# A change to a kernel

A Trainium2 kernel in raw Bass. Each change is traced through the code before it is run; then its result is given, and at the end why.

## The inputs

From the reference program:

~~~python
kernel_name = 'mk_xattn_ffn_d4_seqx_r8_967a18'
~~~

The reference program's inputs, by name, type and shape:

~~~text
x: float32 [32, 128, 128]
ctx_1024: float32 [32, 128, 128]
mask_SxS2_bk1: bool [128, 128]
L0_xattn_Wq: float32 [128, 128]
L0_xattn_bq: float32 [128]
L0_xattn_Wk: float32 [128, 128]
L0_xattn_bk: float32 [128]
L0_xattn_Wv: float32 [128, 128]
L0_xattn_bv: float32 [128]
L0_xattn_Wo: float32 [128, 128]
L0_xattn_bo: float32 [128]
L0_ffn_gate_w: float32 [8, 128]
L0_ffn_wg: float32 [8, 64, 128]
L0_ffn_wu: float32 [8, 64, 128]
L0_ffn_wd: float32 [8, 128, 64]
L0_ffn_sg: float32 [64, 128]
L0_ffn_su: float32 [64, 128]
L0_ffn_sd: float32 [128, 64]
L1_xattn_Wq: float32 [128, 128]
L1_xattn_Wk: float32 [128, 128]
L1_xattn_Wv: float32 [128, 128]
L1_xattn_bq: float32 [128]
L1_xattn_bk: float32 [128]
L1_xattn_bv: float32 [128]
L1_xattn_Wo: float32 [128, 128]
L1_xattn_bo: float32 [128]
L1_ffn_gate_w: float32 [128, 8]
L1_ffn_w1: float32 [8, 128, 512]
L1_ffn_b1: float32 [8, 512]
L1_ffn_w2: float32 [8, 512, 128]
L1_ffn_b2: float32 [8, 128]
L2_xattn_wq: float32 [128, 128]
L2_xattn_bq: float32 [128]
L2_xattn_wk: float32 [128, 128]
L2_xattn_bk: float32 [128]
L2_xattn_wv: float32 [128, 128]
L2_xattn_bv: float32 [128]
L2_xattn_wo: float32 [128, 128]
L2_xattn_bo: float32 [128]
L2_ffn_router_indices: int32 [256, 2]
L2_ffn_routing_weights: float32 [256, 8]
L2_ffn_gate_up_proj: float32 [8, 128, 256]
L2_ffn_gate_up_proj_bias: float32 [8, 256]
L2_ffn_down_proj: float32 [8, 128, 128]
L2_ffn_down_proj_bias: float32 [8, 128]
L3_xattn_Wq: float32 [128, 128]
L3_xattn_bq: float32 [128]
L3_xattn_Wk: float32 [128, 128]
L3_xattn_bk: float32 [128]
L3_xattn_Wv: float32 [128, 128]
L3_xattn_bv: float32 [128]
L3_xattn_Wo: float32 [128, 128]
L3_xattn_bo: float32 [128]
L3_ffn_gate_w: float32 [128, 64]
L3_ffn_shared_gate_w: float32 [128, 1]
L3_ffn_shared_gate_up_w: float32 [128, 512]
L3_ffn_shared_down_w: float32 [256, 128]
L3_ffn_expert_gate_up_w: float32 [64, 128, 128]
L3_ffn_expert_down_w: float32 [64, 64, 128]
~~~

## The kernel

This version passes the check below. Parts that the changes do not touch are left out, as marked.

~~~python
from contextlib import ExitStack
import numpy as np
import concourse.bass as bass
from concourse import mybir
F32 = mybir.dt.float32
BF16 = mybir.dt.bfloat16
I32 = mybir.dt.int32
U8 = mybir.dt.uint8
ALU = mybir.AluOpType
ACT = mybir.ActivationFunctionType
AX = mybir.AxisListType.X
P = 128
NT = 32
T = NT * P
GT = 4
GN = GT * P
NG = NT // GT
H, HD = 16, 8
# ... lines 19 to 22 left out
HALVES = 2
BLOCKS = NT // HALVES + 8
# ... lines 25 to 28 left out
def semaphores(nc, c, prefix, names):
    taken = [c.ctx.enter_context(nc.semaphore(f"{prefix}_{n}", num=c.next_semaphore + k))
             for k, n in enumerate(names.split())]
    c.next_semaphore += len(taken)
    return taken
# ... lines 34 to 47 left out
def ln_vector(nc, c, dve, sems):
    var_ready, root_ready, chain = sems
    nc.vector.tensor_scalar(c.veps[:], c.mv[:, :, 1], EPS, None, ALU.add).then_inc(var_ready, 1)
# ... lines 51 to 53 left out
    nc.vector.tensor_tensor(c.newt[:], c.rstd0[:], c.rstd0[:], ALU.mult).then_inc(chain, 1)
    dve.wait_ge(chain, 2)
    nc.vector.tensor_tensor(c.newt[:], c.newt[:], c.veps[:], ALU.mult).then_inc(chain, 1)
    dve.wait_ge(chain, 3)
    nc.vector.tensor_scalar(c.newt[:], c.newt[:], -0.5, 1.5, ALU.mult, ALU.add).then_inc(chain, 1)
    dve.wait_ge(chain, 4)
    nc.vector.tensor_tensor(c.rstd[:], c.newt[:], c.rstd0[:], ALU.mult).then_inc(chain, 1)
# ... lines 61 to 68 left out
def scratch(nc, ctx, prefix, shapes):
    for name, (shape, dt) in shapes.items():
        yield ctx.enter_context(nc.sbuf_tensor(f"{prefix}_{name}", shape, dt))
# ... lines 72 to 82 left out
        self.live = not isinstance(r, int) or 0 <= n < total
# ... lines 84 to 92 left out
def tokens(first, n=P):
    return slice(first * P, first * P + n)
def project(nc, c, layer, own):
    rope = layer == 3
    pre = f"p{layer}"
    ln = semaphores(nc, c, pre, "var root chain")
    (xn_ready, xt_psum, xt_ready, q_psum, k_psum, v_psum, q_ready, k_ready, v_ready, turned, expanded) = semaphores(
# ... lines 100 to 104 left out
    c.qT, c.kT, c.qbd, c.kbd = scratch(nc, own, f"h{layer}", dict(
        qT=([P, T], F32), kT=([P, T], F32), qbd=([P, 2, 4, GN], F32), kbd=([P, 2, 4, GN], F32)))
    with ExitStack() as inner, nc.Block() as block:
# ... lines 108 to 113 left out
        def _(dve):
            ln_vector(nc, c, dve, ln)
            def normalize(g):
                if g >= 2:
                    dve.wait_ge(xt_psum, g - 1)
                for j in range(GT):
                    t = g * GT + j
                    last = nc.vector.tensor_scalar(xn[:, g % 2, j, :], c.x[:, t, :], c.mv[:, t, 0:1],
                                                   c.rstd[:, t:t + 1], ALU.subtract, ALU.mult)
                last.then_inc(xn_ready, 1)
            def keys(g):
                dve.wait_ge(k_psum, g + 1)
                nc.vector.tensor_scalar(c.kT[:, cols(g)], k_bank[g % 2], bias[1], None, ALU.add).then_inc(k_ready, 1)
            def values(g):
                dve.wait_ge(v_psum, g + 1)
                nc.vector.tensor_tensor(
                    c.v[:, g * GT:(g + 1) * GT, :], v_bank[g % 2].rearrange("p (j f) -> p j f", j=GT),
                    c.brow[:, 2 * layer:2 * layer + 1, :].to_broadcast([P, GT, P]), ALU.add).then_inc(v_ready, 1)
            def turn(g, n):
                b = g % 2
                main, other = (bank.rearrange("p (j t) -> p j t", j=GT) for bank in (q_bank, k_bank)[n])
                cos, sin = (c.rope[:, k:k + 1, :].to_broadcast([P, GT, P]) for k in range(2))
# ... lines 136 to 138 left out
                nc.vector.scalar_tensor_tensor(rot[:, b, n, 0].rearrange("p (j t) -> p j t", j=GT), main, bias[n], cos,
                                               ALU.add, ALU.mult)
                nc.vector.scalar_tensor_tensor(rot[:, b, n, 1].rearrange("p (j t) -> p j t", j=GT), other,
                                               c.bcol[:, 8 + n:9 + n], sin, ALU.add, ALU.mult).then_inc(turned, 1)
            normalize(0)
            for g in range(NG):
                if g + 1 < NG:
                    normalize(g + 1)
                if rope:
                    turn(g, 1)
                    values(g)
                    turn(g, 0)
                else:
                    keys(g)
                    values(g)
        @block.scalar
        def _(act):
            ln_scalar(nc, c, act, ln)
            def transposed(g):
# ... lines 158 to 160 left out
                nc.scalar.activation(xnT[:, g % 2, :], xt_bank[g % 2], ACT.Identity).then_inc(xt_ready, 1)
            def queries(g):
                act.wait_ge(q_psum, g + 1)
                nc.scalar.activation(c.qT[:, cols(g)], q_bank[g % 2], ACT.Identity, bias=bias[0]).then_inc(q_ready, 1)
# ... lines 165 to 168 left out
            load_table(nc, c, ACT.Exp)
        @block.gpsimd
        def _(pool):
            def expand(g):
                pool.wait_ge(k_ready, g + 1)
                for j in range(4):
                    nc.gpsimd.tensor_scalar(c.kbd[:, g, j, :], c.kT[:, cols(g)], c.head_of[:, j:j + 1], 1.0,
                                            ALU.mult, ALU.mult)
                pool.wait_ge(q_ready, g + 1)
                for j in range(4):
                    last = nc.gpsimd.tensor_scalar(c.qbd[:, g, j, :], c.qT[:, cols(g)], c.head_of[:, j:j + 1], 1.0,
                                                   ALU.mult, ALU.mult)
                last.then_inc(expanded, 1)
            def combine(g, n):
                pool.wait_ge(turned, 2 * g + (2 - n))
                out, ready = ((c.qT, q_ready), (c.kT, k_ready))[n]
                nc.gpsimd.tensor_tensor(out[:, cols(g)], rot[:, g % 2, n, 0], rot[:, g % 2, n, 1], ALU.add).then_inc(ready, 1)
            for g in range(NG):
                if rope:
                    combine(g, 1)
                    combine(g, 0)
                if not rope and g in (1, 2):
                    expand(g - 1)
            if rope:
                expand(0)
                expand(1)
            pool.wait_ge(expanded, 2)
        @block.tensor
        def _(pe):
            if layer == 0:
                pe.wait_ge(c.context_in, 16)
            def project_into(banks, g, w, other, src, freed, ready):
                if rope:
                    if g:
                        pe.wait_ge(freed, 2 * g - other)
                    nc.tensor.matmul(banks[0], w, src, start=True, stop=True)
                    nc.tensor.matmul(banks[1], c.wrot[:, other, :], src, start=True, stop=True).then_inc(ready, 1)
                else:
                    if g >= 2:
                        pe.wait_ge(freed, g - 1)
                    nc.tensor.matmul(banks[g % 2], w, src, start=True, stop=True).then_inc(ready, 1)
            for g in range(NG):
                pe.wait_ge(xn_ready, g + 1)
                if g >= 2:
                    pe.wait_ge(xt_ready, g - 1)
                for j in range(GT):
                    last = nc.tensor.transpose(xt_bank[g % 2][:, j * P:(j + 1) * P], xn[:, g % 2, j, :], c.ident[:])
                last.then_inc(xt_psum, 1)
                project_into(k_bank, g, wk, 1, c.ctxT[:, cols(g)], turned if rope else k_ready, k_psum)
                if g >= 2:
                    pe.wait_ge(v_ready, g - 1)
                for j in range(GT):
                    last = nc.tensor.matmul(v_bank[g % 2][:, j * P:(j + 1) * P], c.ctxT[:, tokens(g * GT + j)], wv,
                                            start=True, stop=True)
                last.then_inc(v_psum, 1)
                pe.wait_ge(xt_ready, g + 1)
                project_into(q_bank, g, wq, 0, xnT[:, g % 2, :], turned if rope else q_ready, q_psum)
def attend(nc, c, layer, own):
    scale = 1.0 if layer == 0 else float(1 / np.sqrt(np.float32(HD)))
# ... lines 228 to 402 stand in the diff
                    if u >= 2:
                        dve.wait_ge(at_psum, u - 1)
# ... lines 405 to 450 stand in the diff
            m_heads = m.rearrange("p b (r j) -> p b r j", r=4)
            spread = c.parts.rearrange("p b (r e) -> p b r e", r=4)
# ... lines 453 to 459 stand in the diff
                pool.wait_ge(hi_ready, t + 1)
                nc.gpsimd.tensor_tensor(spread[:, t % 2, :, 4:8], m_heads[:, t % 2], spread[:, t % 2, :, 0:4],
                                        ALU.subtract).then_inc(parts_ready, 1)
            def spread_values(t):
# ... lines 464 to 470 stand in the diff
                    last = nc.gpsimd.tensor_copy(dst[:, :, odd, 16 * odd:16 * odd + HD], src[:, :, odd, :])
                last.then_inc(vx_ready, 1)
            def expand(g, k):
                if not 2 <= g < NG:
# ... lines 475 to 481 stand in the diff
                if k % 2 == 1:
                    last.then_inc(ready, 1)
            for i in range(NT + 2):
                parts(i - 1)
                spread_values(i - 2)
                expand(i // GT + 1, i % GT)
                if i % GT == 0 and i < NT:
                    part = slice(i, i + GT)
                    nc.gpsimd.tensor_tensor(c.x[:, part, :], c.x[:, part, :],
                                            c.brow[:, 2 * layer + 1:2 * layer + 2, :].to_broadcast([P, GT, P]),
                                            ALU.add).then_inc(bo_added, 1)
class Shared:
    def __init__(self, nc, c, w, own, half):
        pre = f"s3{half}"
        self.w, self.base = w, half * NT // 2
        (self.xt_ready, self.up_psum, self.gu_ready, self.h_ready, self.ht_psum, self.ht_ready, self.y_psum,
         self.yg_ready, self.x_ready) = semaphores(nc, c, pre, "xt up gu h htp ht y yg x")
        self.xt, self.g, self.u, self.h, self.hT, self.yg = scratch(nc, own, pre, dict(
            xt=([P, 2, P], F32), g=([P, 2, 2 * P], F32), u=([P, 2, 2 * P], F32), h=([P, 2, 2 * P], F32),
            hT=([P, 2, 2, P], F32), yg=([P, 2, P], F32)))
        self.up_bank, self.ht_bank, self.y_bank = [c.bank[5], c.bank[6]], c.bank[7], c.bank[4]
    def tile(self, i, r, lag=0):
        return Item(i - lag, r, 2, NT // 2)
    def run(self, engine, step, ahead=0):
        run_steps(engine, step, 4, 2, NT // 4 - 2 - ahead, NT // 2 + 3)
def shared_gpsimd(nc, c, s, pool):
    for sem in (s.xt_ready, s.h_ready, s.x_ready):
        pool.sem_inc(sem, 2)
    def stage(a):
        if a.live:
            pool.wait_ge(s.up_psum, free(a.t))
            nc.gpsimd.tensor_copy(s.xt[:, a.b, :], c.xT[:, bass.ds(a.items(P, s.base * P), P)]).then_inc(s.xt_ready, 1)
    def step(i, r):
        up, y = s.tile(i, r), s.tile(i, r, 3)
        if i == 0 and isinstance(r, int):
            stage(up)
        stage(s.tile(i, r, -1))
        if up.live:
            pool.wait_ge(s.gu_ready, done(up.t))
            pool.wait_ge(s.ht_psum, free(up.t))
            nc.gpsimd.tensor_tensor(s.h[:, up.b, :], s.g[:, up.b, :], s.u[:, up.b, :], ALU.mult).then_inc(s.h_ready, 1)
        if y.live:
            pool.wait_ge(s.yg_ready, done(y.t))
            t = y.items(1, s.base)
            nc.gpsimd.tensor_tensor(c.x[:, t, :], c.x[:, t, :], s.yg[:, y.b, :], ALU.add).then_inc(s.x_ready, 1)
    s.run(pool, step, ahead=1)
def shared_scalar(nc, c, s, act):
    for sem in (s.gu_ready, s.ht_ready, s.yg_ready):
        act.sem_inc(sem, 2)
    def step(i, r):
        up, ht, y = s.tile(i, r), s.tile(i, r, 2), s.tile(i, r, 3)
        if up.live:
# ... lines 534 to 536 left out
            nc.scalar.activation(s.u[:, up.b, :], s.up_bank[up.b][:, 2 * P:4 * P], ACT.Identity).then_inc(s.gu_ready, 1)
        if ht.live:
            act.wait_ge(s.ht_psum, done(ht.t))
            act.wait_ge(s.y_psum, free(ht.t))
            nc.scalar.activation(s.hT[:, ht.b].rearrange("p k t -> p (k t)"), s.ht_bank[:, 0:2 * P],
                                 ACT.Identity).then_inc(s.ht_ready, 1)
        if y.live:
            act.wait_ge(s.y_psum, done(y.t))
            act.wait_ge(s.x_ready, free(y.t))
            nc.scalar.activation(s.yg[:, y.b, :], s.y_bank[:, 0:P], ACT.Identity,
                                 scale=c.shared_gate[:, bass.ds(y.items(1, s.base), 1)]).then_inc(s.yg_ready, 1)
    s.run(act, step)
def shared_tensor(nc, c, s, pe):
    for sem in (s.up_psum, s.ht_psum, s.y_psum):
        pe.sem_inc(sem, 2)
    def step(i, r):
# ... lines 553 to 557 left out
        if ht.live:
            pe.wait_ge(s.h_ready, done(ht.t))
            pe.wait_ge(s.ht_ready, ht.items(1, 2))
            for k in range(2):
                last = nc.tensor.transpose(s.ht_bank[:, k * P:(k + 1) * P], s.h[:, ht.b, k * P:(k + 1) * P], c.ident[:])
            last.then_inc(s.ht_psum, 1)
        if y.live:
# ... lines 565 to 569 left out
            last.then_inc(s.y_psum, 1)
    s.run(pe, step)
def route(nc, c, layer, experts, top, loads, shared_weights=None):
    pre = f"r{layer}"
    ln = semaphores(nc, c, pre, "var root chain")
    (xn_ready, xt_psum, xt_ready, xt_kept, log_psum, log_ready, soft, exp_ready, gate_ready, gate_in) = semaphores(
        nc, c, pre, "xn xtp xt keep lp log soft exp shared gate")
    loaded, = semaphores(nc, c, pre, "loaded")
    table_out = semaphores(nc, c, pre, "out0 out1")
    E = loads[0][0].shape[-1]
    gate = loads[0][0]
    big, rows = layer == 3, layer == 1
    xt_bank, log_bank = [c.bank[n] for n in (0, 1)], [c.bank[n] for n in (2, 3)]
    with ExitStack() as own, nc.Block() as block:
        xn, xnT, logits, mx, tot = scratch(nc, own, pre, dict(
            xn=([P, 2, GT, P], F32), xnT=([P, 2, GN], F32), logits=([P, NT, E], F32), mx=([P, NT], F32),
# ... lines 586 to 592 left out
        scores = logits[:, :, 0:experts]
# ... lines 594 to 612 left out
        def _(pool):
            pool.sem_inc(xt_kept, 2)
            with pool.Fori(0, NG // 2) as it:
                for b in range(2):
                    g = it * 2 + b
                    if rows:
                        pool.wait_ge(xn_ready, done(g))
                        nc.gpsimd.tensor_copy(c.v[:, bass.ds(g * GT, GT), :], xn[:, b]).then_inc(xt_kept, 1)
# ... lines 621 to 627 left out
        def _(dve):
# ... lines 629 to 644 left out
            links = [0]
            def link(instruction):
                instruction.then_inc(soft, 1)
                links[0] += 1
                dve.wait_ge(soft, links[0])
# ... lines 650 to 653 left out
            dve.wait_ge(exp_ready, 1)
# ... lines 655 to 684 left out
        def _(act):
# ... lines 686 to 688 left out
            def step(i, r):
                a, m = Group(i, r, 0), Group(i, r, 1)
                if a.live:
# ... lines 692 to 695 left out
                    nc.scalar.activation(xnT[:, a.b, :], xt_bank[a.b], ACT.Identity).then_inc(xt_ready, 1)
                if m.live:
                    act.wait_ge(log_psum, done(m.t))
                    nc.scalar.activation(logits[:, bass.ds(m.items(GT), GT), :],
                                         log_bank[m.b][:, 0:GT * E].rearrange("p (j e) -> p j e", j=GT),
                                         ACT.Identity).then_inc(log_ready, 1)
# ... lines 702 to 707 left out
            nc.scalar.activation(scores, scores, ACT.Exp).then_inc(exp_ready, 1)
# ... lines 709 to 736 left out
def gated_mlp(nc, c, w):
    pre = "g0"
    (xt_ready, up_psum, silu_ready, h_ready, hw_ready, ht_psum, ht_ready, y_psum, x_ready, stats_ready, mv_ready,
     x_stored, zero_fill) = semaphores(nc, c, pre, "xt up silu h hw htp ht y x bn mv xst fill")
    chunks = 5
    LAG = dict(UP=0, HW=1, HT=2, Y=3, X=4)
    FIRST, U, LOOPS, LAST = 4, 2, 14, NT + LAG["X"]
# ... lines 744 to 746 left out
    with ExitStack() as own, nc.Block() as block:
        xt, act_g, h, hT, xs, stats, mvs = scratch(nc, own, pre, dict(
# ... lines 749 to 761 left out
        def _(pe):
            for s in (up_psum, ht_psum, y_psum):
                pe.sem_inc(s, 2)
            def step(i, r):
# ... lines 766 to 771 left out
                if ht.live:
# ... lines 773 to 776 left out
                    nc.tensor.transpose(hs_bank[0:64, 0:P], h[:, ht.b, 512:576], c.ident[:]).then_inc(ht_psum, 1)
                if y.live:
                    pe.wait_ge(ht_ready, done(y.t))
                    pe.wait_ge(x_ready, y.items(1, 2))
                    for k in range(chunks):
                        rows = slice(0, 64 if k == 4 else P)
                        last = nc.tensor.matmul(y_bank[:, 0:P], hT[rows, y.b, k, :], w["wd"][rows, k, :],
                                                start=k == 0, stop=k == chunks - 1)
                    last.then_inc(y_psum, 1)
# ... lines 786 to 791 left out
        def _(act):
            for s in (xt_ready, silu_ready, ht_ready):
                act.sem_inc(s, 2)
            def stage(a):
                if a.live:
                    act.wait_ge(up_psum, free(a.t))
                    nc.scalar.activation(xt[:, a.b, :], c.xT[:, bass.ds(a.t * P, P)], ACT.Identity).then_inc(xt_ready, 1)
            def step(i, r):
# ... lines 800 to 802 left out
                if ht.live:
                    act.wait_ge(ht_psum, done(ht.t))
                    act.wait_ge(y_psum, free(ht.t))
                    nc.scalar.activation(hT[:, ht.b, 0:4, :].rearrange("p k t -> p (k t)"), ht_bank[:, 0:4 * P],
                                         ACT.Identity)
                    nc.scalar.activation(hT[0:64, ht.b, 4, :], hs_bank[0:64, 0:P], ACT.Identity).then_inc(ht_ready, 1)
# ... lines 809 to 817 left out
        def _(dve):
            for s in (h_ready, x_ready):
                dve.sem_inc(s, 2)
            def step(i, r):
                up, xx = (Tile(i, r, LAG[k]) for k in ("UP", "X"))
                if xx.live:
                    dve.wait_ge(y_psum, done(xx.t))
                    dve.wait_ge(x_stored, free(xx.t))
                    nc.vector.tensor_tensor(xs[:, xx.b, :], c.x[:, xx.t, :], y_bank[:, 0:P], ALU.add).then_inc(x_ready, 1)
                    dve.wait_ge(x_ready, done(xx.t))
                    nc.vector.bn_stats(stats[:, xx.b, :], xs[:, xx.b, :]).then_inc(stats_ready, 1)
                    dve.wait_ge(stats_ready, xx.t + 1)
                if up.live:
# ... lines 831 to 834 left out
                    nc.vector.tensor_tensor(h[:, up.b, 512:576], act_g[:, up.b, 512:576], shared_bank[:, 64:128],
                                            ALU.mult).then_inc(h_ready, 1)
                if xx.live:
                    nc.vector.bn_aggr(mvs[:, xx.b, :], stats[:, xx.b, :]).then_inc(mv_ready, 1)
            run_steps(dve, step, FIRST, U, LOOPS, LAST)
        @block.gpsimd
        def _(pool):
            for s in (hw_ready, x_stored):
                pool.sem_inc(s, 2)
            def step(i, r):
                up, xx = (Tile(i, r, LAG[k]) for k in ("UP", "X"))
                if up.live:
# ... lines 847 to 849 left out
                    nc.gpsimd.tensor_tensor(cols, cols, gates, ALU.mult).then_inc(hw_ready, 1)
# ... lines 851 to 855 left out
def places(nc, c, d):
    EX, HT = 8, NT // HALVES
    loaded, made, counts_psum, links = semaphores(nc, c, "l1", "load made counts link")
    within, total = (c.bank[n][:, 0:NT * EX].rearrange("p (g j e) -> p g j e", g=HALVES, j=HT) for n in (0, 1))
    with ExitStack() as own, nc.Block() as block:
# ... lines 861 to 872 left out
        def _(pe):
# ... lines 874 to 876 left out
            nc.tensor.matmul(c.bank[1][:, 0:NT * EX], ones[:], flat, start=True, stop=True).then_inc(counts_psum, 1)
# ... lines 878 to 881 left out
        def _(dve):
            count = [0]
            def link(instruction):
                instruction.then_inc(links, 1)
                count[0] += 1
                dve.wait_ge(links, count[0])
# ... lines 888 to 935 left out
            NB = HALVES * BLOCKS
# ... lines 937 to 939 left out
def routed_gelu(nc, c, w):
    CH, XB = 4, 4
    HT, NB, FF = NT // HALVES, HALVES * BLOCKS, 512
    (xt_psum, xt_ready, h_psum, hb_ready, gelu_ready, ht_psum, ht_ready, y_psum, y_ready, added, stats_ready) = semaphores(
        nc, c, "e1", "xtp xt h hb gelu htp ht yp y add bn")
    placed = gpsimd_dma_semaphores(nc, c, "e1", "place0 place1")
    back = gpsimd_dma_semaphores(nc, c, "e1", " ".join(f"back{n}" for n in range(8)))
    block_in = semaphores(nc, c, "e1", "in0 in1 in2 in3")
    y_out = semaphores(nc, c, "e1", "out0 out1")
    xt_bank, h_bank, ht_bank, y_bank = ([c.bank[n], c.bank[n + 1]] for n in (0, 2, 4, 6))
    FIRST, U, LOOPS, LAST = 4, 4, NB // 4 - 1, NB + 6
    LAG = dict(X=0, UP=1, HT=3, Y=1 + PAIR_LAG, STORE=6)
# ... lines 952 to 954 left out
    with ExitStack() as own, nc.Block() as block:
        xb, xT, hb, h, hT, y, stats = scratch(nc, own, "e1", dict(
            xb=([P, XB, P], F32), xT=([P, 2, P], F32), hb=([P, 2, FF], F32), h=([P, 2, FF], F32),
            hT=([P, 2, CH, P], F32), y=([P, 2, P], F32), stats=([P, NT, 6], F32)))
        def rows(halves, a):
            half = a.n // BLOCKS
            return halves[half][bass.ds(a.items(P, -half * BLOCKS * P), P), :]
        @block.gpsimd
        def _(pool):
# ... lines 964 to 966 left out
            for half in range(HALVES):
                pool.wait_ge(placed[half], 16 * HT)
                for k in range(2):
                    pool.wait_ge(y_out[k], 16 * (half + 1) * BLOCKS // 2 + 16)
                for j in range(half * HT, (half + 1) * HT):
                    nc.gpsimd.indirect_dma_start(c.v[:, j, :], None, c.slots_y[half][:, :],
                                                 bass.IndirectOffsetOnAxis(ap=c.slot[:, j:j + 1], axis=0)
                                                 ).then_inc(back[j // TB], 16)
        @block.sync
        def _(sp):
            for s in y_out:
                sp.sem_inc(s, 16)
            def step(i, r):
                x, yy = Block(i, r), Block(i, r, LAG["STORE"])
                if x.live:
                    if x.n >= XB:
                        sp.wait_ge(xt_psum, x.items(1, -1))
                    sp.dma_start(xb[:, x.n % XB, :], rows(c.slots_x, x)).then_inc(block_in[x.n % XB], 16)
# ... lines 985 to 1106 left out
        routed_gelu(nc, c, dict(w1=w1, b1=b1, w2=w2, b2=b2))
def ffn2(nc, c, d):
    EX, TILES, LIMIT, ALPHA = 8, 2, 7.0, 1.702
# ... lines 1110 to 1112 left out
     inter_ready, y_psum, yb_ready, acc_ready, cw_links, stats_ready) = semaphores(
        nc, c, "e2", "load xn xtp xt h gate upc up sig glu inter y yb acc cw bn")
    h_bank, y_bank, xt_bank = [c.bank[0], c.bank[1]], [c.bank[2], c.bank[3]], c.bank[4]
    with ExitStack() as own, nc.Block() as block:
# ... lines 1117 to 1119 left out
        xn, xT, idx_f, picked, cw, gate, up, sig, glu, inter, yb, stats = scratch(nc, own, "e2", dict(
# ... lines 1121 to 1233 left out
def dispatch(nc, c, d, weights, w):
    HALF = T // 2
    ROUNDS = CAPACITY // 8
    (loaded, sel_psum, sel_read, searched, links, moved, twice, tok_psum, stored, weights_in) = semaphores(
        nc, c, "d3", "load sp sr search link moved twice tp stored win")
    tok_bank = c.bank[3]
    with ExitStack() as own, nc.Block() as block:
# ... lines 1241 to 1278 left out
        def _(dve):
# ... lines 1280 to 1313 left out
            for k in range(2):
                half = slice(k * 64, k * 64 + 64)
# ... lines 1316 to 1318 left out
def experts(nc, c, w):
    PAIRS, XB, AHEAD, I = 32, 8, 6, 64
# ... lines 1321 to 1326 left out
    FIRST, U, LOOPS, LAST = XB, XB, PAIRS // XB - 1, PAIRS + 3
    with ExitStack() as own, nc.Block() as block:
        rows, xT, silu, h, hT, ys = scratch(nc, own, "x3", dict(
            rows=([P, XB, P + 64], F32), xT=([P, 2, P], F32),
# ... lines 1331 to 1464 left out
def setup(nc, c, d):
    loaded, cleared, stats, zeroed, c.context_in = semaphores(nc, c, "su", "load clear stats zero context")
    with ExitStack() as own:
        before, within, ident_rows, umask, minus = scratch(nc, own, "su", dict(
            before=([P, 2, 4, P], F32), within=([P, 2, 4, 32], F32), ident_rows=([P, 4, P], F32),
# ... lines 1470 to 1516 left out
def build(nc, d, out, stages=range(8)):
    with ExitStack() as ctx:
# ... lines 1519 to 1521 left out
        def sb(name, shape, dt=F32):
            return ctx.enter_context(nc.sbuf_tensor(name, shape, dt))
        c.psum = ctx.enter_context(nc.psum_tensor("psum", [P, 8, 512], F32))
        c.bank = [c.psum[:, n, :] for n in range(8)]
# ... lines 1526 to 1533 left out
        c.ident = sb("ident_sb", [P, P])
        c.identb = sb("ident_bf", [P, P], BF16)
        c.causal = sb("causal_sb", [P, 2, P])
        c.mask = sb("mask_sb", [P, 2, 4, 4, P], BF16)
        c.ident_rows = sb("ident_rows", [P, 4, P], BF16)
        c.before = sb("before_sb", [P, 2, 4, P], BF16)
        c.within = sb("within_sb", [P, 2, 4, 32], BF16)
        c.minus = sb("minus_sb", [P, 4, P], BF16)
        c.head_of = sb("head_of", [P, 4])
        c.parts = sb("max_parts", [P, 2, P], BF16)
        c.mv = sb("mean_var", [P, NT, 2])
        c.stats0 = sb("stats0", [P, NT, 6])
        c.stats = sb("stats", [P, 2, 6])
# ... lines 1547 to 1553 left out
        c.vx = sb("v_x", [P, 2, H, 32])
# ... lines 1555 to 1559 left out
        for layer in range(4):
# ... lines 1561 to 1575 left out
def host_arrays(i):
    f = {}
    at = lambda n, k: np.asarray(i[f"L{n}_xattn_{k if n != 2 else k.lower()}"])
# ... lines 1579 to 1625 left out
    mask = np.asarray(i["mask_SxS2_bk1"]).view(np.uint8)
    f["umask"] = np.ascontiguousarray(np.tile(np.stack([mask, mask.T]).reshape(2, 4, 32, P).transpose(2, 0, 1, 3),
                                              (4, 1, 1, 1)))
    f["ident_rows"] = np.ascontiguousarray(np.tile(f["ident"].reshape(4, 32, P).transpose(1, 0, 2), (4, 1, 1)))
    block, place, row = np.arange(P) // 32, np.arange(P) % 32, np.arange(32)[:, None]
    before = np.zeros((32, 2, 4, P), np.float32)
# ... lines 1632 to 1636 left out
    within = np.stack([(col > row) | (row == 31), (col < row) | (row == 0)], 1).astype(np.float32)
    f["before"] = np.ascontiguousarray(np.tile(before, (4, 1, 1, 1)))
    f["within"] = np.ascontiguousarray(np.tile(np.repeat(within[:, :, None, :], 4, 2), (4, 1, 1, 1)))
# ... lines 1640 to 1657 left out
~~~

## The check

Each version is built for the chip and then run in the instruction-level simulator with its race detector on. The run must end, and the outputs must be finite and agree with the reference within bounds. A version can fail by a data race, a semaphore race, a deadlock, NaN or inf, wrong values, a read of memory that it has not written, or a refusal by the build. The simulator fills memory that was never written with NaN and refuses most reads of bytes that still belong to an earlier tile. The race detector takes semaphore waits and drains, with what follows from them, as order. Queue order serves between TensorE's matmuls and transposes, except in the row-tile case below; on another engine it does not order a compute instruction's write after an earlier compute instruction's read, whatever the distance. It also counts as data races, when nothing orders them, two engines on one PSUM bank and 32-partition quadrant, reads included; two matmuls from different row tiles of one tiling mode into one bank and quadrant; and two Pool instructions in which different Q7 cores both read or both write the same 16 partitions, the cores being counted from each operand's start partition. A wait on an engine's compute instruction covers its earlier compute instructions. Most reads of SBUF or PSUM bytes last written under another tensor's name are refused, padding included.

## Change 1, to the kernel above

~~~diff
--- before.py
+++ after.py
@@ -228,175 +228,145 @@
     causal, masked = layer == 0, layer in (0, 2)
     (keys_wide, queries_wide, scores, maxed, hi_ready, parts_ready, mt_psum, mt_ready, st_psum, exp_ready, vx_ready,
      pv_psum, pv_ready, back_psum, rd_ready, n_ready, at_psum, at_ready, y_psum, bo_added, x_ready,
-     stats_ready) = semaphores(
+     stats_ready, links) = semaphores(
         nc, c, f"a{layer}",
-        "kx qx s max hi parts mtp mt st exp vx pvp pv back rd n atp at y bo x bn")
+        "kx qx s max hi parts mtp mt st exp vx pvp pv back rd n atp at y bo x bn link")
     wo = c.wa[:, layer, 3, :]
-    units = [[c.bank[2 * u], c.bank[2 * u + 1]] for u in range(3)]
-    both_banks = [c.psum[:, 2 * u:2 * u + 2, :].rearrange("p b n -> p (b n)") for u in range(3)]
+    score_bank, turned_bank = c.bank[0:3], c.bank[3:6]
     pv = c.bank[6][:, 0:2 * P].rearrange("p (a q) -> p a q", a=2)
-    back = c.bank[6][:, 2 * P:4 * P]
-    at = c.bank[7][:, 0:P]
-    y = c.bank[7][:, P:2 * P]
-    mt_turned = c.bank[7][:, 2 * P:2 * P + P // 2].bitcast(BF16)
+    at = c.bank[6][:, 2 * P:3 * P]
+    mt_turned = c.bank[6][:, 3 * P:3 * P + P // 2].bitcast(BF16)
+    back = c.bank[7][:, 0:2 * P]
+    y = c.bank[7][:, 2 * P:3 * P]
     LAST = NT + 6
-    SCORES_0, TURNED_1, TURNED_0, SCORES_1 = range(4)
+    SCORE_ROWS, TURNED_ROWS = (0, 1, 2, 3), (2, 3, 0, 1)
     def live(t):
         return 0 <= t < NT
-    def unit(step, fill):
-        return (4 * step + fill) % 3
     def rows(r):
         return slice(32 * r, 32 * r + 32)
     def within(t):
         return slice(t % GT * P, t % GT * P + P)
     with nc.Block() as block:
-        pt, m, mt, pvs, rd, an, at_sb = scratch(nc, own, f"a{layer}", dict(
+        pt, m, mt, pvs, rd, an, at_sb, half_mean = scratch(nc, own, f"a{layer}", dict(
             pt=([P, 2, H, P], F32), m=([P, 2, H], F32), mt=([P, 2, P], BF16),
-            pvs=([P, 2, 2, P], F32), rd=([P, 2, H], F32), an=([P, 2, P], F32), at=([P, 2, P], F32)))
+            pvs=([P, 2, 2, P], F32), rd=([P, 2, H], F32), an=([P, 2, P], F32), at=([P, 2, P], F32),
+            hm=([P, 2, NT], F32)))
         @block.tensor
         def _(pe):
-            def score_heads(t, p, banks):
-                for n in range(2):
-                    r = rows(2 * p + n)
-                    last = nc.tensor.matmul(banks[n], c.qT[r, tokens(t)], c.kbd[r, t // GT % 2, :, within(t)],
-                                            start=True, stop=not masked)
-                return last
-            def turned_heads(t, p, banks):
-                for n in range(2):
-                    r = rows(2 * p + n)
-                    nc.tensor.matmul(banks[n], c.kT[r, tokens(t)], c.qbd[r, t // GT % 2, :, within(t)],
-                                     start=True, stop=False)
-            def masks(s, p, banks, side):
-                for n in range(2):
-                    r = rows(2 * p + n)
-                    if causal:
-                        last = nc.tensor.matmul(banks[n].rearrange("p (h k) -> p h k", h=4)[:, :, 32 * s:32 * s + 32],
-                                                c.before[r, side, s, :], c.within[r, side], start=False,
-                                                stop=side == 0 and s == 3)
-                    else:
-                        last = nc.tensor.matmul(banks[n], c.ident_rows[r, s, :],
-                                                c.mask[r, side, s].rearrange("p h k -> p (h k)"), start=False,
-                                                stop=side == 0 and s == 3)
-                return last
-            def less_max(t, j, p, banks):
-                for n in range(2):
-                    r = rows(2 * p + n)
-                    last = nc.tensor.matmul(banks[n][:, j * P:(j + 1) * P], c.minus[r, j, :], mt[r, t % 2, :],
-                                            start=False, stop=j == 3)
-                return last
-            def fill(i, ps, pt_, first):
-                s, st = i, i - 2
-                s_banks = units[unit(i, SCORES_0 if ps == 0 else SCORES_1)]
-                st_banks = units[unit(i, TURNED_1 if pt_ == 1 else TURNED_0)]
-                def do_scores():
-                    if ps == 0 and s % GT == 0 and s >= 2 * GT:
-                        pe.wait_ge(keys_wide, s // GT - 1)
-                    if ps == 0 and live(i - 3):
-                        pe.wait_ge(exp_ready, 2 * (i - 3) + 1)
-                    if ps == 1:
-                        pe.wait_ge(maxed, 2 * i + 1)
-                    return score_heads(s, ps, s_banks)
-                def do_turned():
-                    if st % GT == 0 and st >= 2 * GT:
-                        pe.wait_ge(queries_wide, st // GT - 1)
-                    pe.wait_ge(mt_ready, st + 1)
-                    if pt_ == 1 and live(i - 3):
-                        pe.wait_ge(exp_ready, 2 * (i - 3) + 2)
-                    if pt_ == 0:
-                        pe.wait_ge(maxed, 2 * min(i - 1, NT - 1) + 2)
-                    turned_heads(st, pt_, st_banks)
-                last_s = None
-                if first == "scores":
+            def score_heads(t, n):
+                job, r = 4 * t + n, rows(SCORE_ROWS[n])
+                if n == 0 and t % GT == 0 and t >= 2 * GT:
+                    pe.wait_ge(keys_wide, t // GT - 1)
+                if job >= 3:
+                    pe.wait_ge(maxed, job - 2)
+                return nc.tensor.matmul(score_bank[job % 3], c.qT[r, tokens(t)], c.kbd[r, t // GT % 2, :, within(t)],
+                                        start=True, stop=not masked)
+            def turned_heads(t, n):
+                job, r = 4 * t + n, rows(TURNED_ROWS[n])
+                if n == 0 and t % GT == 0 and t >= 2 * GT:
+                    pe.wait_ge(queries_wide, t // GT - 1)
+                if job >= 3:
+                    pe.wait_ge(exp_ready, job - 2)
+                nc.tensor.matmul(turned_bank[job % 3], c.kT[r, tokens(t)], c.qbd[r, t // GT % 2, :, within(t)],
+                                 start=True, stop=False)
+            def masks(s, r, bank, side, stop):
+                if causal:
+                    return nc.tensor.matmul(bank.rearrange("p (h k) -> p h k", h=4)[:, :, 32 * s:32 * s + 32],
+                                            c.before[r, side, s, :], c.within[r, side], start=False, stop=stop)
+                return nc.tensor.matmul(bank, c.ident_rows[r, s, :], c.mask[r, side, s].rearrange("p h k -> p (h k)"),
+                                        start=False, stop=stop)
+            def fill(s, st, half):
+                jobs = (2 * half, 2 * half + 1)
+                for n in jobs:
                     if live(s):
-                        last_s = do_scores()
+                        last = score_heads(s, n)
+                        if not masked:
+                            last.then_inc(scores, 1)
                     if live(st):
-                        do_turned()
-                else:
-                    if live(st):
-                        do_turned()
-                    if live(s):
-                        last_s = do_scores()
-                for k in range(4):
-                    if masked and live(s):
-                        last_s = masks(k, ps, s_banks, 0)
-                    if k == 3 and last_s is not None and masked:
-                        last_s.then_inc(scores, 1)
-                    if live(st):
-                        if masked:
-                            masks(k, pt_, st_banks, 1)
-                        last = less_max(st, k, pt_, st_banks)
-                        if k == 3:
-                            last.then_inc(st_psum, 1)
-                if last_s is not None and not masked:
-                    last_s.then_inc(scores, 1)
-            def turn_max(t):
-                if live(t):
-                    pe.wait_ge(parts_ready, t + 1)
-                    if live(t - 4):
-                        pe.wait_ge(at_ready, t - 3)
-                    if live(t - 5):
-                        pe.wait_ge(x_ready, t - 4)
-                    nc.tensor.transpose(mt_turned, c.parts[:, t % 2, :], c.identb[:]).then_inc(mt_psum, 1)
-            def values(t):
-                if not live(t):
-                    return
-                pe.wait_ge(vx_ready, t + 1)
-                pe.wait_ge(exp_ready, 2 * t + 2)
-                if t >= 1:
-                    pe.wait_ge(n_ready, t)
-                for f in range(2):
-                    for odd in range(2):
-                        for g in range(4):
-                            h = 8 * f + 2 * g + odd
-                            last = nc.tensor.matmul(pv[32 * g:32 * g + 32, f, :], c.vx[:, t % 2, h, :], pt[:, t % 2, h, :],
-                                                    start=odd == 0, stop=odd == 1)
+                        turned_heads(st, n)
+                if masked:
+                    for k in range(4):
+                        for n in jobs:
+                            if live(s):
+                                last = masks(k, rows(SCORE_ROWS[n]), score_bank[(4 * s + n) % 3], 0, k == 3)
+                                if k == 3:
+                                    last.then_inc(scores, 1)
+                            if live(st):
+                                masks(k, rows(TURNED_ROWS[n]), turned_bank[(4 * st + n) % 3], 1, False)
+                if live(st):
+                    if half == 0:
+                        pe.wait_ge(mt_ready, st + 1)
+                    for j in range(4):
+                        for n in jobs:
+                            r = rows(TURNED_ROWS[n])
+                            last = nc.tensor.matmul(turned_bank[(4 * st + n) % 3][:, j * P:(j + 1) * P], c.minus[r, j, :],
+                                                    mt[r, st % 2, :], start=False, stop=j == 3)
+                            if j == 3:
+                                last.then_inc(st_psum, 1)
+            def values(t, f):
+                for odd in range(2):
+                    for g in range(4):
+                        h = 8 * f + 2 * g + odd
+                        last = nc.tensor.matmul(pv[32 * g:32 * g + 32, f, :], c.vx[:, t % 2, h, :], pt[:, t % 2, h, :],
+                                                start=odd == 0, stop=odd == 1)
                 last.then_inc(pv_psum, 1)
             for i in range(LAST):
-                fill(i, 0, 1, "scores")
-                values(i - 3)
-                turn_max(i - 1)
-                fill(i, 1, 0, "turned")
+                fill(i, i - 2, 0)
                 if live(i - 3):
                     t = i - 3
-                    pe.wait_ge(pv_ready, t + 1)
+                    pe.wait_ge(vx_ready, t + 1)
+                    pe.wait_ge(exp_ready, 4 * t + 2)
+                    if t >= 1:
+                        pe.wait_ge(pv_ready, 2 * t)
+                    if t >= 2:
+                        pe.wait_ge(at_ready, t - 1)
+                    values(t, 1)
+                if live(i - 1):
+                    t = i - 1
+                    pe.wait_ge(parts_ready, t + 1)
+                    if live(i - 5):
+                        pe.wait_ge(at_ready, i - 4)
+                    nc.tensor.transpose(mt_turned, c.parts[:, t % 2, :], c.identb[:]).then_inc(mt_psum, 1)
+                if live(i - 4):
+                    t = i - 4
+                    pe.wait_ge(pv_ready, 2 * t + 2)
+                    if t >= 2:
+                        pe.wait_ge(x_ready, t - 1)
                     for f in range(2):
                         last = nc.tensor.transpose(back[:, f * P:(f + 1) * P], pvs[:, t % 2, f, :], c.ident[:])
                     last.then_inc(back_psum, 1)
+                fill(i, i - 2, 1)
                 if live(i - 1):
                     pe.wait_ge(mt_ready, i)
-                if live(i - 6):
-                    pe.wait_ge(x_ready, i - 5)
+                if live(i - 3):
+                    t = i - 3
+                    pe.wait_ge(exp_ready, 4 * t + 4)
+                    pe.wait_ge(pv_ready, 2 * t + 1)
+                    values(t, 0)
+                if live(i - 4):
+                    t = i - 4
+                    pe.wait_ge(n_ready, t + 1)
+                    nc.tensor.transpose(at, an[:, t % 2, :], c.ident[:]).then_inc(at_psum, 1)
                 if live(i - 5):
                     t = i - 5
                     pe.wait_ge(at_ready, t + 1)
                     nc.tensor.matmul(y, at_sb[:, t % 2, :], wo, start=True, stop=True).then_inc(y_psum, 1)
-                if live(i - 4):
-                    t = i - 4
-                    pe.wait_ge(n_ready, t + 1)
-                    nc.tensor.transpose(at, an[:, t % 2, :], c.ident[:]).then_inc(at_psum, 1)
         @block.vector
         def _(dve):
-            def pair_max(t, p):
-                if not live(t):
-                    return
-                dve.wait_ge(scores, 2 * t + p + 1)
-                if p == 0 and t >= 2:
+            def maximum(t, n):
+                job, r = 4 * t + n, SCORE_ROWS[n]
+                dve.wait_ge(scores, job + 1)
+                if n == 0 and t >= 2:
                     dve.wait_ge(parts_ready, t - 1)
-                two = both_banks[unit(t, SCORES_0 if p == 0 else SCORES_1)]
-                nc.vector.reduce_max(m[:, t % 2, 8 * p:8 * p + 8], two.rearrange("p (h k) -> p h k", h=8),
-                                     AX).then_inc(maxed, 1)
+                nc.vector.reduce_max(m[:, t % 2, 4 * r:4 * r + 4],
+                                     score_bank[job % 3].rearrange("p (h k) -> p h k", h=4), AX).then_inc(maxed, 1)
             heads = back.rearrange("p (h e) -> p h e", h=H)
-            for i in range(LAST):
-                pair_max(i, 0)
-                if live(i - 6):
-                    t = i - 6
-                    dve.wait_ge(x_ready, t + 1)
-                    nc.vector.bn_stats(c.stats[:, t % 2, :], c.x[:, t, :]).then_inc(stats_ready, 1)
-                    dve.wait_ge(stats_ready, t + 1)
-                    nc.vector.bn_aggr(c.mv[:, t, :], c.stats[:, t % 2, :])
-                pair_max(i, 1)
-                if live(i - 3):
-                    u = i - 3
+            for i in range(LAST + 1):
+                if live(i):
+                    maximum(i, 0)
+                    maximum(i, 1)
+                if live(i - 4):
+                    u = i - 4
                     dve.wait_ge(back_psum, u + 1)
                     nc.vector.reciprocal(rd[:, u % 2, :], heads[:, :, HD]).then_inc(rd_ready, 1)
                     dve.wait_ge(rd_ready, u + 1)
@@ -405,46 +375,69 @@
                     nc.vector.tensor_tensor(an[:, u % 2, :].rearrange("p (h d) -> p h d", h=H), heads[:, :, 0:HD],
                                             rd[:, u % 2, :].rearrange("p (h a) -> p h a", a=1).to_broadcast([P, H, HD]),
                                             ALU.mult).then_inc(n_ready, 1)
+                if live(i):
+                    maximum(i, 2)
+                    maximum(i, 3)
                 if live(i - 5):
                     t = i - 5
                     dve.wait_ge(y_psum, t + 1)
-                    if live(t + 1):
-                        dve.wait_ge(at_ready, t + 2)
                     dve.wait_ge(bo_added, t // GT + 1)
                     nc.vector.tensor_tensor(c.x[:, t, :], c.x[:, t, :], y, ALU.add).then_inc(x_ready, 1)
+                if live(i - 6):
+                    t = i - 6
+                    dve.wait_ge(x_ready, t + 1)
+                    nc.vector.bn_stats(c.stats0[:, t, :], c.x[:, t, :]).then_inc(stats_ready, 1)
+            dve.wait_ge(stats_ready, NT)
+            mean_even, mean_odd, spread_even, spread_odd = (c.stats0[:, :, k] for k in (1, 4, 2, 5))
+            half, apart = half_mean[:, 0, :], half_mean[:, 1, :]
+            nc.vector.tensor_scalar(half, mean_even, 0.5, None, ALU.mult).then_inc(links, 1)
+            nc.vector.tensor_tensor(c.mv[:, :, 1], spread_even, spread_odd, ALU.add).then_inc(links, 1)
+            dve.wait_ge(links, 1)
+            nc.vector.scalar_tensor_tensor(apart, mean_odd, -0.5, half, ALU.mult, ALU.add).then_inc(links, 1)
+            nc.vector.scalar_tensor_tensor(c.mv[:, :, 0], mean_odd, 0.5, half, ALU.mult, ALU.add)
+            dve.wait_ge(links, 3)
+            nc.vector.tensor_tensor(apart, apart, apart, ALU.mult).then_inc(links, 1)
+            dve.wait_ge(links, 4)
+            nc.vector.scalar_tensor_tensor(c.mv[:, :, 1], c.mv[:, :, 1], 1.0 / P, apart, ALU.mult, ALU.add)
         @block.scalar
         def _(act):
-            def exponentials(i, p):
-                t = i - 2
-                if not live(t):
-                    return
-                act.wait_ge(st_psum, 2 * t + (1 if p == 1 else 2))
-                if p == 1 and t >= 2:
-                    act.wait_ge(pv_psum, t - 1)
-                nc.scalar.activation(pt[:, t % 2, 8 * p:8 * p + 8, :].rearrange("p h q -> p (h q)"),
-                                     both_banks[unit(i, TURNED_1 if p == 1 else TURNED_0)], ACT.Exp,
-                                     scale=scale).then_inc(exp_ready, 1)
+            def exponentials(t, n):
+                job, r = 4 * t + n, TURNED_ROWS[n]
+                act.wait_ge(st_psum, job + 1)
+                if t >= 2:
+                    act.wait_ge(pv_psum, 2 * (t - 2) + (1 if r >= 2 else 2))
+                nc.scalar.activation(pt[:, t % 2, 4 * r:4 * r + 4, :].rearrange("p h q -> p (h q)"), turned_bank[job % 3],
+                                     ACT.Exp, scale=scale).then_inc(exp_ready, 1)
+            def pv_copy(t, f):
+                n = 2 - f
+                act.wait_ge(pv_psum, 2 * t + n)
+                if t >= 2:
+                    act.wait_ge(back_psum, t - 1)
+                nc.scalar.activation(pvs[:, t % 2, f, :], pv[:, f, :], ACT.Identity).then_inc(pv_ready, 1)
             for i in range(LAST):
-                exponentials(i, 1)
+                if live(i - 2):
+                    exponentials(i - 2, 0)
                 if live(i - 1):
                     t = i - 1
                     act.wait_ge(mt_psum, t + 1)
                     if t >= 2:
-                        act.wait_ge(st_psum, 2 * (t - 2) + 2)
+                        act.wait_ge(st_psum, 4 * (t - 2) + 4)
                     nc.scalar.activation(mt[:, t % 2, :], mt_turned, ACT.Identity).then_inc(mt_ready, 1)
                 if live(i - 3):
-                    t = i - 3
-                    act.wait_ge(pv_psum, t + 1)
-                    if t >= 2:
-                        act.wait_ge(back_psum, t - 1)
-                    nc.scalar.activation(pvs[:, t % 2], pv, ACT.Identity).then_inc(pv_ready, 1)
-                exponentials(i, 0)
+                    pv_copy(i - 3, 1)
+                if live(i - 2):
+                    exponentials(i - 2, 1)
+                    exponentials(i - 2, 2)
                 if live(i - 4):
                     t = i - 4
                     act.wait_ge(at_psum, t + 1)
                     if t >= 2:
                         act.wait_ge(y_psum, t - 1)
                     nc.scalar.activation(at_sb[:, t % 2, :], at, ACT.Identity).then_inc(at_ready, 1)
+                if live(i - 3):
+                    pv_copy(i - 3, 0)
+                if live(i - 2):
+                    exponentials(i - 2, 3)
             load_table(nc, c, ACT.Sqrt)
         @block.gpsimd
         def _(pool):
@@ -453,7 +446,7 @@
             def parts(t):
                 if not live(t):
                     return
-                pool.wait_ge(maxed, 2 * t + 2)
+                pool.wait_ge(maxed, 4 * t + 4)
                 if t >= 2:
                     pool.wait_ge(mt_psum, t - 1)
                 nc.gpsimd.tensor_copy(spread[:, t % 2, :, 0:4], m_heads[:, t % 2]).then_inc(hi_ready, 1)
@@ -464,7 +457,7 @@
                 if not live(t):
                     return
                 if t >= 2:
-                    pool.wait_ge(pv_psum, t - 1)
+                    pool.wait_ge(pv_psum, 2 * (t - 1))
                 src = c.v[:, t, :].rearrange("p (g o d) -> p g o d", o=2, d=HD)
                 dst = c.vx[:, t % 2].rearrange("p (g o) e -> p g o e", o=2)
                 for odd in range(2):
@@ -475,7 +468,7 @@
                     return
                 wide, of, freed, ready = ((c.kbd, c.kT, scores, keys_wide), (c.qbd, c.qT, st_psum, queries_wide))[k // 2]
                 if k % 2 == 0:
-                    pool.wait_ge(freed, 2 * GT * (g - 1))
+                    pool.wait_ge(freed, 4 * GT * (g - 1))
                 for j in (2 * (k % 2), 2 * (k % 2) + 1):
                     last = nc.gpsimd.tensor_scalar(wide[:, g % 2, j, :], of[:, g * GN:(g + 1) * GN],
                                                    c.head_of[:, j:j + 1], 1.0, ALU.mult, ALU.mult)
~~~

### Trace

**Step 1, inventory by hunk.**
- Semaphores: `links` joins the list.
- Banks: `score_bank` is 0-2 and `turned_bank` is 3-5, one bank per job. Bank 6 holds `pv`, `at` and `mt_turned`. Bank 7 holds `back` and `y`.
- Scratch: `half_mean` [P,2,NT] F32 is added, 256 bytes per partition.
- TensorE: `fill` is split into halves of two jobs, `values(t, f)` into two halves, and `back` moves to lag 4. The waits on `x_ready` at lags 5 and 6 go, and `x_ready >= t-1` comes in before `back`.
- Vector: four maxima per tile, the `an` work at lag 4, `bn_stats` into `c.stats0`, and a hand-written aggregation. The `at_ready` wait before the `y` add goes.
- Scalar: one exponential per job, and `pv_copy` per half.
- Pool: counts become 4 per tile for `maxed`, `scores` and `st_psum`, and 2 per tile for `pv_psum`.

**Step 2, score banks.** Can a score matmul meet the previous reader, or another row tile, in its bank? Job J uses bank J%3 and waits `maxed >= J-2`, the maximum of job J-3. Job 3 waits for 1, job 66 for 64, job 127 for 125. That maximum followed all matmuls of J-3 through `scores`, so row tiles are ordered too. The two jobs of one half use adjacent residues, hence different banks. Closed.

**Step 3, turned banks.** `pe.wait_ge(exp_ready, job - 2)` covers the exponential of job-3 in the same way. `less_max` needs `mt_ready >= st+1`, waited for in half 0. Each exponential waits `st_psum >= job+1`. Half 0 handles rows 2, 3 (heads 8-15), and `values(t,1)` waits `exp_ready >= 4t+2`. Half 1 handles rows 0, 1, and `values(t,0)` waits 4t+4. Overwriting `pt` waits `pv_psum` 2(t-2)+1 for r>=2, otherwise +2, which matches the order f=1, then f=0. Closed.

**Step 4, liveness.** Trip i=10: turned job (8,3) needs the exponential of (8,0), which half 0 released. `back(6)` needs `pv_ready` 14, both copies issued by ScalarE in trip 9. Vector reaches `maximum(10,2)` after `an(6)`, which needs `back_psum` 7, issued before half 1. Score job (10,3) needs only the maximum of (10,0). `mt(9)` needs `parts(9)`, which needs `maxed` 40, the end of Vector trip 9. ScalarE waits for `at(6)` before `pv_copy(7,0)`. TensorE issues `values(7,0)` and then `at(6)` without needing that copy. No cycle appears.

**Step 5, bank 6.** TensorE writes, per trip, `values(i-3,1)`, `mt(i-1)`, `values(i-3,0)`, `at(i-4)`. ScalarE reads `mt(i-1)`, `pv` f=1, `at(i-4)`, `pv` f=0.
- The first write waits `pv_ready >= 2t`, the last read of the trip before. At i=3, `mt_ready >= 2` was taken in trip 2.
- The f=1 copy comes after the wait on `mt_psum`, so it cannot meet the `mt` transpose.
- `values(t,0)` waits `mt_ready` (while live) and `pv_ready >= 2t+1`.
- The f=0 copy follows the wait on `at_psum`.
- At i=35 `at(31)` is written after `back` waited `pv_ready >= 64`.

Accumulation: by the Trainium skill's PSUM page, a start clears the bank's bits in the written quadrants. Here each `g` has its own quadrant, and odd=0 and odd=1 of one `f` finish before another start there. Closed.

**Step 6, bank 7, first and middle trips.** Writers are `back(i-4)` and `y(i-5)`; the reader is Vector.
- i=4: `back(0)`, then `n_ready >= 1` before `at`.
- i=5: `back(1)` follows that wait; `n_ready >= 2` precedes `y(0)`.
- i=6: `back(2)` has `pe.wait_ge(x_ready, t - 1)` = 1, the add of `y(0)`; then `n_ready` 3, then `y(1)`.
- i=20: `back(16)` waits `x_ready` 15, the add of `y(14)`; then `y(15)`.

So `y` depends on the wait placed inside `if live(i - 4)`, before `back`.

**Step 7, bank 7, last trips.** Does the protection survive when `back` ends?
- i=35: `back(31)` waits `x_ready >= 30`, the add of `y(29)`. `at(31)` waits `n_ready >= 32`. `y(30)` is written and raises `y_psum` to 31.
- i=36: `live(36)`, `live(34)`, `live(33)` and `live(35)` are false, and `live(i - 4)` is `live(32)`, false. No `back`, no `x_ready` wait. `live(31)` is true: `pe.wait_ge(at_ready, t + 1)` is 32, then the matmul into `y` for tile 31.

The add of `y(30)` reads the same columns after `y_psum >= 31`, raising `x_ready` to 31. Could `at_ready` 32 imply it? That comes from the copy of `at(31)`, which waits `at_psum >= 32` and `y_psum >= 30`. `at_psum` 32 follows `n_ready` 32, raised by Vector in its trip 35 before the `y(30)` add of that trip. No link in the chain passes through `x_ready` 31. The removed `if live(i - 6): pe.wait_ge(x_ready, i - 5)` gave exactly 31 at i=36.

The other direction is open too: `y_psum >= 31` is already met by `y(30)`, so the Vector read need not precede or follow `y(31)`. The Trainium skill's PSUM page also makes a TensorE write beside a VectorE read in one bank and quadrant a collision. The pair is unordered on the same bytes.

**Step 8, rest of Vector.** `rd` reuse: `back(u)` comes after TensorE waited `n_ready >= u`, so the write follows the old read. `an` is guarded by `at_psum >= u-1`, `m` by `parts_ready >= t-1`.

The aggregation: `apart` = (even mean − odd mean)/2, mean = half the sum, variance = (spreads)/128 + apart², the right formula if fields 2 and 5 are count times variance; the printed code does not state the layout. `links` waits 1, 3, 4 match in-order increments on one engine. `stats0` is written for all 32 tiles before `stats_ready >= NT`. No fault is shown.

**Step 9, Pool and build.** `freed >= 16(g-1)` covers group g-2 in full. `parts` waits 4t+4, and `spread_values` waits 2(t-1), both halves of t-2. `mt_turned` is 64 words at 3P in bank 6, `y` ends at word 384 of bank 7; both fit. The one extra semaphore cannot be totalled because allocation lines are left out; nothing printed shows a refusal.

**Step 10, forecast.** The fault of step 7 stands: the write of `y(31)` against Vector's read of `y(30)`, unordered by any wait, in every layer that runs `attend`. It follows from the program on every schedule, so a detector of ordering should report it in the first layer's tail. Nothing found earlier stops the run before that, so a data race is expected.

Verdict before the run: it fails with a data race (chance of passing: 4 in 100).

### Result

The version failed with a data race.

~~~text
PsumBankConflict: PSUM bank conflict (core 0): PE WRITE(psum) and the earlier DVE READ(psum) both use PSUM bank 7, partitions 0-31, and nothing orders them: the earlier instruction is DVE instruction #384 and engine PE is only synchronized with DVE instructions through #383.
Prior Instruction I-4266 : DVE TensorTensor wait:S[a0_bo]>=8 out=[dt.float32@x_sb_set+3840:[[4096, 128], [1, 128]]] in=[dt.float32@x_sb_set+3840:[[4096, 128], [1, 128]], dt.float32@psum_set+3840:[[4096, 128], [1, 128]]] op=AluOpType.add  update:S[a0_x]++1
Current Instruction I-3669 :  PE Matmult wait:S[a0_at]>=32 out=[dt.float32@psum_set+3840:[[4096, 128], [1, 128]]] in=[dt.float32@w_attn_set+384:[[2048, 128], [1, 128]], dt.float32@a0_at_set+128:[[256, 128], [1, 128]]] start_tensor_calc=True stop_tensor_calc=True tile_size=(128, 128) tile_position=(0, 0)  update:S[a0_y]++1
~~~

## Trying a fix

Step 7 found this: PE I-3669, waiting `a0_at` >= 32, is the `y(31)` write. DVE #384 (I-4266, raising `a0_x`) is the add of `y(30)`, in bank 7. PE is synchronized only through DVE #383. The `y` write needs its own `x_ready` wait.

~~~diff
--- before.py
+++ after.py
@@ -351,4 +351,6 @@
                     t = i - 5
                     pe.wait_ge(at_ready, t + 1)
+                    if t >= 1:
+                        pe.wait_ge(x_ready, t)
                     nc.tensor.matmul(y, at_sb[:, t % 2, :], wo, start=True, stop=True).then_inc(y_psum, 1)
         @block.vector
~~~

Each `y(t)` now waits for the add of `y(t-1)`; at t = 31 that is `x_ready` 31. For earlier tiles, `back` already takes the same count. Vector raises 31 after `y(30)` without needing `y(31)`, so no cycle arises. No semaphore or space is added. What remains is a fault hidden behind the first, in later layers or in the hand-written aggregation, whose field layout is not printed. The other bank 7 and bank 6 tails recount as ordered. Chance of passing: 88 in 100.

The patched version passed the check.

The pass confirms the one missing order and that the added wait closes no cycle. It cures the fault: every earlier tile's wait repeats the count taken before `back`, so new order arises only at tile 31. It puts back the count that the removed `if live(i - 6)` wait took before `y`; the rest of the change stays. A form limited to that tile would also serve. The check accepts the aggregation's values; the patched version was not run on a chip.

## Why change 1 failed

The deciding rule is the check's own: two engines on one PSUM bank and quadrant need an order, and a semaphore wait on a compute instruction covers the instruction counted, the compute instructions before it on that engine, and what follows from the waits that these had taken. Before the change, the wait for the previous add stood under `if live(i - 6)`, a guard still true when the last `y` is written. On a chip, the same words may be overwritten before they are read, or the accesses may collide (not run).

The trace in hindsight. Step 7 decided it: at i=36 there is "No `back`, no `x_ready` wait", and `at_ready` 32 does not imply `x_ready` 31.

One conclusion is too strong. Step 6 says that `y` depends on the `x_ready` wait before `back`, but the `n_ready` wait before `at` also covers the previous add of `y`, since Vector raises that count in trip i after the add of its trip i-1. Both waits stand under `live(i - 4)`, so step 7's finding is unchanged. Step 4 calls `maxed` 40 the end of Vector trip 9, but that trip's add of `y(4)` and `bn_stats` of tile 3 come after it; the count is met earlier than stated, so this adds no cycle.

Step 8's variance formula rested on an assumed `bn_stats` layout, and step 9's semaphore total on left-out lines. The pass of the patched version, which differs from the failing one only by the `x_ready` wait, settles both doubts for the check, along with the liveness, bank 6 and Pool counts. The trace named no second fault, and the run showed none.

To carry over. When a software-pipelined change moves a buffer-reuse wait under another stage's liveness guard, run the drain trips by hand: check whether the writer still runs after that guard turns false, and what then orders it behind the last reader.
